# A change to a kernel

A Trainium2 kernel in raw Bass. Each change is traced through the code before it is run; then its result is given, and at the end why.

## The inputs

From the reference program:

~~~python
kernel_name = 'mk_xattn_ffn_d1_seqx_r2_5da952'
~~~

The reference program's inputs, by name, type and shape:

~~~text
x: float32 [16, 512, 512]
ctx_2048: float32 [16, 512, 1024]
mask_BxS2_if0: int32 [16, 512]
L0_xattn_W_in: float32 [512, 512]
L0_xattn_b_in: float32 [512]
L0_xattn_g_res: float32 [512]
L0_xattn_g_init: float32 [1024]
L0_ffn_W_r: float32 [512, 512]
L0_ffn_W_k: float32 [512, 512]
L0_ffn_W_v: float32 [512, 512]
L0_ffn_mu_r: float32 [512]
L0_ffn_mu_k: float32 [512]
~~~

## The kernel

This version passes the check below. Parts that the changes do not touch are left out, as marked.

~~~python
import math
from contextlib import ExitStack
import numpy as np
import concourse.bass as bass
from concourse import mybir
F32 = mybir.dt.float32
F32R = mybir.dt.float32r
BF16 = mybir.dt.bfloat16
I32 = mybir.dt.int32
U32 = mybir.dt.uint32
ALU = mybir.AluOpType
ACT = mybir.ActivationFunctionType
P = 128
LN_EPS = 1e-5
RMS_EPS = 1e-5
EPSILON = 0.001
RING = 3
class Batch:
    def __init__(self, q, off):
        self.q, self.off = q + off // RING if isinstance(q, int) else q, off
        if isinstance(q, int):
            self.off = off % RING
        self.fixed = isinstance(q, int)
        self.slot = off % RING
    def number(self):
        return self.q * RING + self.off
    def plus(self, n):
        return Batch(self.q, self.off + n)
    def round(self):
        return self.q + self.off // RING
    def exists(self, count):
        return not self.fixed or 0 <= self.number() < count
def reached(eng, semaphore, batch, per_batch, done):
    value = batch.number() * per_batch + done
    if isinstance(value, int) and value <= 0:
        return
    eng.wait_ge(semaphore, value)
def hold(eng, passed):
    eng.sem_inc(passed, 1)
def batches(eng, iteration, count):
    rounds = (count - 4) // RING
    for n in range(-1, 1):
        iteration(Batch(0, n))
    with eng.Fori(0, rounds) as q:
        for off in range(1, RING + 1):
            iteration(Batch(q, off))
    for n in range(rounds * RING + 1, count):
        iteration(Batch(0, n))
def decay_powers():
    one = np.float32(1.0)
    dt = np.float32(-math.log(-math.expm1(float(np.float32(-EPSILON)))))
    a = np.float32(math.exp(-float(dt)))
    powers = [one]
    while powers[-1] * a > np.finfo(np.float32).tiny:
        powers.append(powers[-1] * a)
    return [float(p) for p in powers]
def build(nc, x, x_turned, ctx, patch_lens, w_in, b_in, g_res, g_init, w_r, w_k, w_v, mu_r, mu_k, out):
    B, S, D = x.shape
    DG = ctx.shape[2]
    C = D // P
    T = S // P
    H16, W32 = 16, 32
    LAST = B - 1
    SCAN = 3
# ... lines 65 to 67 left out
    with ExitStack() as stack:
        def sb(name, shape, dt=F32):
            return stack.enter_context(nc.sbuf_tensor(name, shape, dt))
        def sem(name):
            return stack.enter_context(nc.semaphore(name))
        def sems(names):
            return [sem(name) for name in names.split()]
        bank = [stack.enter_context(nc.psum_tensor(f"bank{i}", [P, 512], F32)) for i in range(8)]
        mask_rows = nc.dram_tensor("mask_rows", [B, S], F32, kind="Internal").ap()
        s_rows = nc.dram_tensor("s_rows", [S, D], F32, kind="Internal").ap()
# ... lines 78 to 88 left out
        patch_of = sb("patch_of", [P, B, T], U32)
        wt_hi = [sb(f"w{n}_hi", [P, C, D], F32R) for n in "irkv"]
        wt_lo = [sb(f"w{n}_lo", [P, C, D], F32R) for n in "irkv"]
        WIN, WR, WK, WV = range(4)
        ring = [sb(f"ring{i}", [P, T, D]) for i in range(RING)]
        xt = sb("xt", [P, C, S])
        xt_hi, xt_lo = sb("xt_hi", [P, C, S], F32R), sb("xt_lo", [P, C, S], F32R)
        normed = sb("normed", [P, T, D])
        xk_hi, xk_lo = sb("xk_hi", [P, C, S], F32R), sb("xk_lo", [P, C, S], F32R)
        xr_hi, xr_lo = sb("xr_hi", [P, C, S], F32R), sb("xr_lo", [P, C, S], F32R)
        gate = sb("gate", [P, T, D])
        scratch = sb("scratch", [P, 4, S])
        ctx_rows = sb("ctx_rows", [P, DG])
# ... lines 102 to 119 left out
        def f32(ap):
            return ap.bitcast(F32)
        staged = [gate, turned[:, :, 1:S + 1], ring[2], gate]
        lens_loaded, bias_loaded, g_ctx_loaded, mus_loaded, g_loaded = sems("lens_loaded bias_loaded g_ctx_loaded mus_loaded g_loaded")
        w_loaded = [sem(f"w_loaded{i}") for i in range(4)]
        x_loaded = [sem(f"x_loaded{i}") for i in range(RING)]
        xt_loaded, ctx_loaded = sems("xt_loaded ctx_loaded")
        half_ready, ident_ready, average_ready, counts_ready, decay_ready, decay_hi_ready, decay_lo_ready = sems(
            "half_ready ident_ready average_ready counts_ready decay_ready decay_hi_ready decay_lo_ready")
        zero_ready, ones_ready, zeros_ready, s_zeroed, g_ready, mus_ready = sems("zero_ready ones_ready zeros_ready s_zeroed g_ready mus_ready")
        pad_ready, plug_step, index_turned, hots_ready, mask_counted, mask_copied, mask_stored, mask_loaded = sems(
            "pad_ready plug_step index_turned hots_ready mask_counted mask_copied mask_stored mask_loaded")
        plug_turned, patches_ready, table_ready = sems("plug_turned patches_ready table_ready")
        g_applied, w_averaged, w_centred = sems("g_applied w_averaged w_centred")
        w_hi_ready, w_lo_ready = ([sem(f"w{n}_{part}_ready") for n in "irkv"] for part in ("hi", "lo"))
        bn_a_done, mv_a_done, v_a_done, rs_a_done, first_half_read = sems("bn_a_done mv_a_done v_a_done rs_a_done first_half_read")
        xt_hi_ready, xt_lo_ready, proj_done, x2_ready = sems("xt_hi_ready xt_lo_ready proj_done x2_ready")
        bn_c_done, mv_c_done, ms_c_done, v_c_done, rs_c_done = sems("bn_c_done mv_c_done ms_c_done v_c_done rs_c_done")
        u_ready, u_hi_ready, u_lo_ready, s_done, s_copied, s_stored, patch_picked, dep_added = sems(
            "u_ready u_hi_ready u_lo_ready s_done s_copied s_stored patch_picked dep_added")
        far_loaded, far_bn, far_mv, far_ms, far_v, far_rs, far_u, far_u_hi, far_u_lo = sems(
            "far_loaded far_bn far_mv far_ms far_v far_rs far_u far_u_hi far_u_lo")
        far_carried, far_s, far_copied, far_stored, far_over = sems("far_carried far_s far_copied far_stored far_over")
        bn_b_done, mv_b_done, v_b_done, rs_b_done, yn_ready, yn_turned, yt_ready = sems(
            "bn_b_done mv_b_done v_b_done rs_b_done yn_ready yn_turned yt_ready")
        carried, mixed, mix_hi_ready, mix_lo_ready = sems("carried mixed mix_hi_ready mix_lo_ready")
        r_done, gate_ready, k_done, relu_ready, square_ready, ka_hi_ready, ka_lo_ready = sems(
            "r_done gate_ready k_done relu_ready square_ready ka_hi_ready ka_lo_ready")
        v_done, gated, out_ready = sems("v_done gated out_ready")
        stored = [sem(f"stored{t}") for t in range(T)]
        dve_passed, pool_passed = sems("dve_passed pool_passed")
        def tile(t):
            return slice(t * P, (t + 1) * P)
        def is_first(b, n=0):
            return b.fixed and b.number() == n
        def is_last(b):
            return b.fixed and b.number() == LAST
        def ka(b):
            return (xt_hi, xt_lo) if is_last(b) else (xr_hi, xr_lo)
        def scan_bank(b):
            return bank[4 + SCAN if is_first(b, 1) else SCAN]
        def first_bank(b, t):
            return bank[4 + t if is_first(b) else t]
        def mix_row(b, i):
            return (1 - i // C if is_last(b) else i // C), i % C
        x_rows = x.rearrange("b (t p) d -> b p t d", p=P)
        xt_rows = x_turned.rearrange("b (c p) s -> b p c s", p=P)
        out_rows = out.rearrange("b (t p) d -> b p t d", p=P)
        def far_count(eng, b):
            n = b.number()
            return (eng.value_load(far_table[0:1, bass.ds(n, 1)], min_val=0, max_val=1),
                    eng.value_load(far_table[0:1, bass.ds(n + B, 1)], min_val=0, max_val=B - 1))
        SHIFTS = [1 << k for k in range(S.bit_length() - 1)]
        PAD = S // 2
        INDEX_STEP = len(SHIFTS) + 4
        PLUG_STEP = INDEX_STEP + 3 + 2
        block = stack.enter_context(nc.Block())
        @block.sync
        def _(sp):
            def load_w(w, rows):
                sp.dma_start(staged[w][:, :, :], rows.rearrange("(c p) d -> p c d", p=P)).then_inc(w_loaded[w], 16)
            def load_x(b):
                sp.dma_start(ring[b.slot][:, :, :], x_rows[b.number()]).then_inc(x_loaded[b.slot], 16)
            def load_xt(b):
                sp.dma_start(xt[:, :, :], xt_rows[b.number()]).then_inc(xt_loaded, 16)
            def load_ctx(b):
                sp.dma_start(ctx_rows[:, :], ctx[b.number(), 0:P, :]).then_inc(ctx_loaded, 16)
            sp.dma_start(lens[0][:, PAD:PAD + S], patch_lens).then_inc(lens_loaded, 16)
            load_w(WIN, w_in)
            load_xt(Batch(0, 0))
            load_ctx(Batch(0, 0))
            load_x(Batch(0, 0))
            load_w(WR, w_r)
            sp.wait_ge(mask_copied, 1)
            sp.dma_start(mask_rows.rearrange("b (h w) -> h b w", w=W32),
                         mask.rearrange("h (b w) -> h b w", w=W32)).then_inc(mask_stored, 16)
            sp.wait_ge(mask_stored, 16)
            sp.dma_start(mask_b, mask_rows).then_inc(mask_loaded, 16)
            reached(sp, xt_lo_ready, Batch(0, 0), 2, 2)
            load_xt(Batch(0, 1))
            reached(sp, s_stored, Batch(0, 0), 16, 16)
            load_x(Batch(0, 1))
            reached(sp, far_over, Batch(0, 0), 1, 1)
            load_ctx(Batch(0, 1))
            reached(sp, dep_added, Batch(0, 0), T * 16, T * 16)
            load_w(WK, w_k)
            sp.wait_ge(w_lo_ready[WIN], C)
            load_w(WV, w_v)
            def iteration(b):
                new = b.plus(2)
                if new.exists(B) and not is_first(new, 1):
                    reached(sp, dep_added, new.plus(-1), T * 16, T * 16)
                    reached(sp, xt_lo_ready, new.plus(-1), 2, 2)
                    load_xt(new)
                    reached(sp, out_ready, b.plus(-1), T, T)
                    if is_first(new, 2):
                        sp.wait_ge(w_lo_ready[WK], C)
                    load_x(new)
                    reached(sp, far_over, new.plus(-1), 1, 1)
                    load_ctx(new)
                if b.exists(B):
                    for t in range(T):
                        reached(sp, out_ready, b, T, t + 1)
                        sp.dma_start(out_rows[b.number(), :, t, :], gate[:, t, :]).then_inc(stored[t], 16)
            batches(sp, iteration, B)
            for t in range(T):
                sp.wait_ge(stored[t], 16 * B)
        @block.gpsimd
        def _(pool):
            nc.gpsimd.memset(scanned[:, :], 0.0).then_inc(zeros_ready, 1)
            for n in range(2):
                nc.gpsimd.memset(lens[n][:, 0:PAD], 0).then_inc(pad_ready, 1)
            nc.gpsimd.memset(half[:, :], -0.5).then_inc(half_ready, 1)
            nc.gpsimd.memset(average[:, :], 1.0 / D).then_inc(average_ready, 1)
            nc.gpsimd.memset(ident[:, :], 0.0).then_inc(ident_ready, 1)
            pool.wait_ge(ident_ready, 1)
            nc.gpsimd.affine_select(out=ident[:, :], in_=ident[:, :], compare_op=ALU.not_equal, fill=1.0, base=0,
                                    pattern=[[-1, P]], channel_multiplier=1).then_inc(ident_ready, 1)
            nc.gpsimd.iota(count_i[:, :], pattern=[[1, W32]], base=0, channel_multiplier=0).then_inc(counts_ready, 1)
            def make_decay():
                nc.gpsimd.memset(decay[:, :, :], 0.0).then_inc(decay_ready, 1)
                steps = 1
                for k, value in enumerate(powers):
                    for which, base in ((0, 0), (1, P)):
                        pool.wait_ge(decay_ready, max(steps - 1, 1))
                        nc.gpsimd.affine_select(out=decay[:, which, :], in_=decay[:, which, :],
                                                compare_op=ALU.not_equal, fill=value, base=base - k,
                                                pattern=[[1, P]], channel_multiplier=-1).then_inc(decay_ready, 1)
                        steps += 1
            def root_a(b):
                reached(pool, v_a_done, b, 1, 1)
                reached(pool, x2_ready, b.plus(-1), T, T)
                nc.gpsimd.tensor_tensor(rs_a[:, :, 0], v_a[:, b.slot, :], half[:, :], ALU.pow).then_inc(rs_a_done, 1)
            def root_b(b):
                reached(pool, v_b_done, b, 1, 1)
                reached(pool, yn_ready, b.plus(-1), T, T)
                nc.gpsimd.tensor_tensor(rs_b[:, :, 0], v_b[:, :, 0], half[:, :], ALU.pow).then_inc(rs_b_done, 1)
            def root_c(b):
                reached(pool, v_c_done, b, 1, 1)
                reached(pool, u_ready, b.plus(-1), 1, 1)
                nc.gpsimd.tensor_tensor(rs_c[:, :], v_c[:, 1:2], half[:, 0:1], ALU.pow).then_inc(rs_c_done, 1)
            def far(b):
                n = far_count(pool, b)
                with pool.If(n[0] > 0):
                    for c in range(1, T):
                        done = n[1] * (T - 1) + c
                        if c == 1:
                            reached(pool, u_ready, b, 1, 1)
                        else:
                            pool.wait_ge(far_u, done - 1)
                        hold(pool, pool_passed)
                        pool.dma_start(ctx_rows[:, :], ctx[b.number(), c * P:(c + 1) * P, :]).then_inc(far_loaded, 16)
                        pool.wait_ge(far_v, done)
                        nc.gpsimd.tensor_tensor(rs_c[:, :], v_c[:, 1:2], half[:, 0:1], ALU.pow).then_inc(far_rs, 1)
                        pool.wait_ge(far_copied, done)
                        hold(pool, pool_passed)
                        pool.dma_start(s_rows[c * P:(c + 1) * P, :],
                                       far_scanned[:, :]).then_inc(far_stored, 16)
                        pool.wait_ge(far_stored, done * 16)
                        hold(pool, pool_passed)
            def add_patches(b):
# ... lines 281 to 288 left out
                for t in range(T):
                    pool.indirect_dma_start(ring[b.slot][:, t, :], None, s_rows[:, :],
                                            bass.IndirectOffsetOnAxis(ap=patch_now[:, t:t + 1], axis=0),
                                            compute_op=ALU.add).then_inc(dep_added, 16)
            def iteration(b):
                nxt, new = b.plus(1), b.plus(2)
# ... lines 295 to 321 left out
        def _(pe):
            def product(where, lhs_hi, lhs_lo, rhs_hi, rhs_lo, start, stop):
                nc.tensor.matmul(where, lhs_hi, rhs_hi, start=start, stop=False)
                nc.tensor.matmul(where, lhs_hi, rhs_lo, start=False, stop=False)
                return nc.tensor.matmul(where, lhs_lo, rhs_hi, start=False, stop=stop)
            def project_tile(b, t, c):
                last = product(first_bank(b, t)[:, :], xt_hi[:, c, tile(t)], xt_lo[:, c, tile(t)],
                               wt_hi[WIN][:, c, :], wt_lo[WIN][:, c, :], c == 0, c == C - 1)
                if c == C - 1:
                    last.then_inc(proj_done, 1)
                elif is_first(b) and c == C // 2 - 1 and t == T - 1:
                    last.then_inc(first_half_read, 1)
            def project(b):
                for t in range(T):
                    reached(pe, yt_ready, b.plus(-1), T, t + 1)
                    if t == 0:
                        reached(pe, xt_lo_ready, b, 2, 2)
                    for c in range(C):
                        project_tile(b, t, c)
            def scan(b):
                reached(pe, u_lo_ready, b, 1, 1)
                product(scan_bank(b)[:, :], decay_hi[:, 0, :], decay_lo[:, 0, :], u_hi[:, :], u_lo[:, :],
                        True, True).then_inc(s_done, 1)
            def far(b):
                n = far_count(pe, b)
                with pe.If(n[0] > 0):
                    for c in range(1, T):
                        done = n[1] * (T - 1) + c
                        if c > 1:
                            pe.wait_ge(far_copied, done - 1)
                        else:
                            reached(pe, s_copied, b, 1, 1)
                        product(scan_bank(b)[:, :], decay_hi[:, 1, :], decay_lo[:, 1, :], u_hi[:, :], u_lo[:, :],
                                True, False).then_inc(far_carried, 1)
                        pe.wait_ge(far_u_lo, done)
                        product(scan_bank(b)[:, :], decay_hi[:, 0, :], decay_lo[:, 0, :], u_hi[:, :], u_lo[:, :],
                                False, True).then_inc(far_s, 1)
            def gate_product(b):
                order = [(t, c) for t in range(T) for c in range(C)]
                if is_first(b):
                    order = [(t, c) for c in range(C) for t in range(T)]
                for t, c in order:
                    if c == 0:
                        reached(pe, gated, b.plus(-1), T, t + 1)
                    if t == 0:
                        reached(pe, mix_lo_ready, b, 2 * C, c + 1 + (C if is_last(b) else 0))
                        if is_first(b):
                            pe.wait_ge(w_lo_ready[WR], C)
                    last = product(bank[4 + t][:, :], xr_hi[:, c, tile(t)], xr_lo[:, c, tile(t)],
                                   wt_hi[WR][:, c, :], wt_lo[WR][:, c, :], c == 0, c == C - 1)
                    if c == C - 1:
                        last.then_inc(r_done, 1)
            def key_product(b):
                for m in range(C):
                    if is_first(b):
                        pe.wait_ge(w_lo_ready[WK], C)
                    if is_last(b):
                        reached(pe, yt_ready, b, T, T)
                    else:
                        reached(pe, x2_ready, b.plus(1), T, m + 1)
                    for c in range(C):
                        if m == 0:
                            reached(pe, mix_lo_ready, b, 2 * C, c + 1 + (0 if is_last(b) else C))
                        last = product(bank[m][:, :], wt_hi[WK][:, c, tile(m)], wt_lo[WK][:, c, tile(m)],
                                       xk_hi[:, c, :], xk_lo[:, c, :], c == 0, c == C - 1)
                    last.then_inc(k_done, 1)
            def value_product(b, t, first, last):
                ka_hi, ka_lo = ka(b)
                if first == 0:
                    reached(pe, gate_ready, b, T, t + 1)
                    if is_first(b) and t == 0:
                        pe.wait_ge(w_lo_ready[WV], C)
                for m in range(first, last):
                    if t == 0:
                        reached(pe, ka_lo_ready, b, C, m + 1)
                    done = product(bank[4 + t][:, :], ka_hi[:, m, tile(t)], ka_lo[:, m, tile(t)],
                                   wt_hi[WV][:, m, :], wt_lo[WV][:, m, :], m == 0, m == C - 1)
                if last == C:
                    done.then_inc(v_done, 1)
            def turn(b):
                for t in range(T):
                    reached(pe, yn_ready, b, T, t + 1)
                    if b.plus(-1).exists(B):
                        reached(pe, relu_ready, b.plus(-1), C, t + 1)
                    if t == SCAN and b.plus(1).exists(B):
                        reached(pe, s_copied, b.plus(1), 1, 1)
                        reached(pe, far_over, b.plus(1), 1, 1)
                    for c in range(C):
                        last = nc.tensor.transpose(first_bank(b, t)[:, tile(c)], normed[:, t, c * P:(c + 1) * P],
                                                   ident[:, :])
                    last.then_inc(yn_turned, 1)
            def iteration(b):
                nxt, new = b.plus(1), b.plus(2)
                if is_first(nxt):
                    first_steps(new)
                    return
                if nxt.exists(B) and not is_first(nxt, 1):
                    project(nxt)
                if b.exists(B) and not is_last(b):
                    gate_product(b)
                    key_product(b)
                    if is_last(nxt):
                        turn(nxt)
                    value_product(b, 0, 0, C - 1)
                    value_product(b, 1, 0, C - 1)
                    value_product(b, 0, C - 1, C)
                    value_product(b, 1, C - 1, C)
                if is_last(b):
                    key_product(b)
                    gate_product(b)
                    for t in range(T):
                        value_product(b, t, 0, C)
                if new.exists(B):
                    scan(new)
                    far(new)
                if b.exists(B) and not is_last(b):
                    for t in range(2, T):
                        value_product(b, t, 0, C)
                if nxt.exists(B) and not is_last(nxt):
                    turn(nxt)
            def first_steps(b):
                reached(pe, far_over, b.plus(-1), 1, 1)
                for c in range(C):
                    reached(pe, xt_lo_ready, b, 2, c // 2 + 1)
                    for t in range(T - 1):
                        project_tile(b, t, c)
                reached(pe, x2_ready, b.plus(-1), T, T)
                scan(b)
                far(b)
                turn(b.plus(-1))
                for c in range(C):
                    project_tile(b, T - 1, c)
            def average_chunk(c):
                pe.wait_ge(g_applied, c + 1)
                return nc.tensor.matmul(bank[2][:, :], average[:, :], staged[WIN][:, c, :], start=c == 0, stop=c == C - 1)
            pe.wait_ge(average_ready, 1)
            for c in range(C // 2):
                average_chunk(c)
            pe.wait_ge(ident_ready, 2)
            pe.wait_ge(plug_step, INDEX_STEP)
            for j in range(T):
                last = nc.tensor.transpose(bank[1][:, j * B:(j + 1) * B], index_f[:, tile(j)], ident[0:B, 0:B])
            last.then_inc(index_turned, 1)
            for c in range(C // 2, C):
# ... lines 466 to 468 left out
            for n in range(B):
                for j in range(T):
                    last = nc.tensor.matmul(bank[0][0:H16, n * W32:(n + 1) * W32], high_hot[:, j * B + n, :],
                                            low_hot[:, j * B + n, :], start=j == 0, stop=j == T - 1)
            last.then_inc(mask_counted, 1)
            pe.wait_ge(decay_lo_ready, 1)
            scan(Batch(0, 0))
            for c in range(C):
                reached(pe, xt_lo_ready, Batch(0, 0), 2, c // 2 + 1)
                pe.wait_ge(w_lo_ready[WIN], c + 1)
                for t in range(T):
                    project_tile(Batch(0, 0), t, c)
                    if c == 0 and t == 1:
                        pe.wait_ge(plug_step, PLUG_STEP)
                        for j in range(T):
                            nc.tensor.transpose(bank[0][:, j * B:(j + 1) * B], plug_b[:, tile(j)], ident[0:B, 0:B])
                        nc.tensor.matmul(bank[1][0:1, 0:B], plug_b[:, S - 1:S], ident[0:B, 0:B], start=True,
                                         stop=True).then_inc(plug_turned, 1)
                if c == 2:
# ... lines 488 to 491 left out
        def _(act):
            def copy(to, of):
                return nc.scalar.activation(to, of, ACT.Copy)
            def weight_hi(w):
                for c in range(C):
                    if w == WIN:
                        act.wait_ge(w_centred, c + 1)
                    else:
                        act.wait_ge(w_loaded[w], 16)
                    copy(wt_hi[w][:, c, :], staged[w][:, c, :]).then_inc(w_hi_ready[w], 1)
            def x_hi(b, n):
                reached(act, xt_loaded, b, 16, 16)
                if is_first(b, 1) and n == 0:
                    act.wait_ge(first_half_read, 1)
                else:
                    reached(act, proj_done, b.plus(-1), T, T)
                copy(xt_hi[:, 2 * n:2 * n + 2, :], xt[:, 2 * n:2 * n + 2, :]).then_inc(xt_hi_ready, 1)
            def u_high(b):
                reached(act, u_ready, b, 1, 1)
                reached(act, far_over, b.plus(-1), 1, 1)
                reached(act, s_done, b.plus(-1), 1, 1)
                copy(u_hi[:, :], u[:, :]).then_inc(u_hi_ready, 1)
            def store_scan(b):
                reached(act, s_copied, b, 1, 1)
                reached(act, dep_added, b.plus(-1), T * 16, T * 16)
                act.dma_start(s_rows[0:P, :], scanned[:, :]).then_inc(s_stored, 16)
            def carry(b, i):
                which, c = mix_row(b, i)
                if i >= 2:
                    reached(act, mixed, b, 2 * C, i - 1)
                nc.scalar.activation(scratch[:, i % 2, :], turned[:, c, 0:S], ACT.Copy,
                                     scale=mus[:, 2 + which, c:c + 1]).then_inc(carried, 1)
# ... lines 524 to 540 left out
            def gates(b):
                for t in range(T):
                    reached(act, r_done, b, T, t + 1)
                    reached(act, stored[t], b, 16, 0)
                    if is_first(b):
                        act.wait_ge(w_lo_ready[WV], C)
                    nc.scalar.activation(gate[:, t, :], bank[4 + t][:, :], ACT.Sigmoid).then_inc(gate_ready, 1)
            def squares(b):
                for m in range(C):
                    reached(act, k_done, b, C, m + 1)
                    if m == 0:
                        reached(act, mix_lo_ready, b, 2 * C, 2 * C)
                    if m >= 2:
                        reached(act, ka_lo_ready, b, C, m - 1)
                    nc.scalar.activation(scratch[:, m % 2, :], bank[m][:, :], ACT.Relu).then_inc(relu_ready, 1)
                    reached(act, relu_ready, b, C, m + 1)
                    nc.scalar.activation(scratch[:, 2 + m % 2, :], scratch[:, m % 2, :], ACT.Square).then_inc(square_ready, 1)
                    reached(act, square_ready, b, C, m + 1)
                    copy(ka(b)[0][:, m, :], scratch[:, 2 + m % 2, :]).then_inc(ka_hi_ready, 1)
            def turned_out(b):
                for t in range(T):
                    reached(act, yn_turned, b, T, t + 1)
                    if t == 0:
                        reached(act, mix_lo_ready, b.plus(-1), 2 * C, 2 * C)
                        if is_first(b):
                            act.wait_ge(w_lo_ready[WR], C)
                    copy(turned[:, :, 1 + t * P:1 + (t + 1) * P],
                         first_bank(b, t)[:, :].rearrange("p (c n) -> p c n", c=C)).then_inc(yt_ready, 1)
# ... lines 569 to 611 left out
            for n in range(1, T):
                act.dma_start(s_rows[tile(n), :], scanned[:, :]).then_inc(s_zeroed, 16)
            act.wait_ge(g_loaded, 16)
            act.wait_ge(w_loaded[WIN], 16)
# ... lines 616 to 631 left out
        def _(dve):
            steps = [0]
            def step(instruction):
                instruction.then_inc(plug_step, 1)
                steps[0] += 1
                dve.wait_ge(plug_step, steps[0])
            def low(to, whole, high):
                return nc.vector.tensor_tensor(to, whole, high, ALU.subtract)
            def u_low(b):
                reached(dve, u_hi_ready, b, 1, 1)
                low(u_lo[:, :], u[:, :], f32(u_hi[:, :])).then_inc(u_lo_ready, 1)
            def scan_out(b):
                reached(dve, s_done, b, 1, 1)
                reached(dve, s_stored, b, 16, 0)
                nc.vector.tensor_tensor(scanned[:, :], scan_bank(b)[:, :], bias[:, :], ALU.add).then_inc(s_copied, 1)
            def x_lo(b, n):
                reached(dve, xt_hi_ready, b, 2, n + 1)
                low(xt_lo[:, 2 * n:2 * n + 2, :], xt[:, 2 * n:2 * n + 2, :],
                    f32(xt_hi[:, 2 * n:2 * n + 2, :])).then_inc(xt_lo_ready, 1)
            def weight_lo(w, first=0, last=C):
                for c in range(first, last):
                    dve.wait_ge(w_hi_ready[w], c + 1)
                    low(wt_lo[w][:, c, :], staged[w][:, c, :], f32(wt_hi[w][:, c, :])).then_inc(w_lo_ready[w], 1)
            def add_out(b, t):
                reached(dve, gated, b, T, t + 1)
                nc.vector.tensor_tensor(gate[:, t, :], gate[:, t, :], ring[b.slot][:, t, :], ALU.add).then_inc(out_ready, 1)
            def statistics_a(b, t):
                dve.wait_ge(x_loaded[b.slot], (b.round() + 1) * 16)
                nc.vector.bn_stats(bn_a[:, t, :], ring[b.slot][:, t, :]).then_inc(bn_a_done, 1)
            def stats_a(b, first=0):
                for t in range(first, T):
                    statistics_a(b, t)
                reached(dve, bn_a_done, b, T, T)
                hold(dve, dve_passed)
                for t in range(T):
                    nc.vector.bn_aggr(mv_a[:, t, :], bn_a[:, t, :]).then_inc(mv_a_done, 1)
                reached(dve, mv_a_done, b, T, T)
                nc.vector.tensor_scalar(v_a[:, b.slot, :], mv_a[:, :, 1], 1.0 + RMS_EPS, RMS_EPS * LN_EPS,
                                        ALU.mult, ALU.add).then_inc(v_a_done, 1)
            def stats_c(b):
                reached(dve, ctx_loaded, b, 16, 16)
                for h in range(2):
                    nc.vector.bn_stats(bn_c[:, 6 * h:6 * h + 6], ctx_rows[:, h * D:(h + 1) * D]).then_inc(bn_c_done, 1)
                reached(dve, bn_c_done, b, 2, 2)
                hold(dve, dve_passed)
                nc.vector.bn_aggr(mv_c[:, :], bn_c[:, :]).then_inc(mv_c_done, 1)
                reached(dve, mv_c_done, b, 1, 1)
                nc.vector.scalar_tensor_tensor(v_c[:, 0:1], mv_c[:, 0:1], mv_c[:, 0:1], mv_c[:, 1:2],
                                               ALU.mult, ALU.add).then_inc(ms_c_done, 1)
                reached(dve, ms_c_done, b, 1, 1)
                nc.vector.tensor_scalar(v_c[:, 1:2], v_c[:, 0:1], RMS_EPS, None, ALU.add).then_inc(v_c_done, 1)
            def scan_input(b):
                reached(dve, rs_c_done, b, 1, 1)
                reached(dve, u_lo_ready, b.plus(-1), 1, 1)
                nc.vector.scalar_tensor_tensor(u[:, :], ctx_rows[:, 0:D], rs_c[:, :], g_ctx[:, :],
                                               ALU.mult, ALU.mult).then_inc(u_ready, 1)
            def far(b):
                n = far_count(dve, b)
                with dve.If(n[0] > 0):
                    for c in range(1, T):
                        done = n[1] * (T - 1) + c
                        dve.wait_ge(far_loaded, done * 16)
                        for h in range(2):
                            nc.vector.bn_stats(bn_c[:, 6 * h:6 * h + 6], ctx_rows[:, h * D:(h + 1) * D]).then_inc(far_bn, 1)
                        dve.wait_ge(far_bn, done * 2)
                        hold(dve, dve_passed)
                        nc.vector.bn_aggr(mv_c[:, :], bn_c[:, :]).then_inc(far_mv, 1)
                        dve.wait_ge(far_mv, done)
                        nc.vector.scalar_tensor_tensor(v_c[:, 0:1], mv_c[:, 0:1], mv_c[:, 0:1], mv_c[:, 1:2],
                                                       ALU.mult, ALU.add).then_inc(far_ms, 1)
                        dve.wait_ge(far_ms, done)
                        nc.vector.tensor_scalar(v_c[:, 1:2], v_c[:, 0:1], RMS_EPS, None, ALU.add).then_inc(far_v, 1)
                        dve.wait_ge(far_rs, done)
                        nc.vector.scalar_tensor_tensor(u[:, :], ctx_rows[:, 0:D], rs_c[:, :], g_ctx[:, :],
                                                       ALU.mult, ALU.mult).then_inc(far_u, 1)
                        dve.wait_ge(far_u, done)
                        dve.wait_ge(far_carried, done)
                        nc.vector.tensor_copy(u_hi[:, :], u[:, :]).then_inc(far_u_hi, 1)
                        dve.wait_ge(far_u_hi, done)
                        low(u_lo[:, :], u[:, :], f32(u_hi[:, :])).then_inc(far_u_lo, 1)
                        dve.wait_ge(far_s, done)
                        if c > 1:
                            dve.wait_ge(far_stored, (done - 1) * 16)
                        nc.vector.tensor_tensor(far_scanned[:, :], scan_bank(b)[:, :], bias[:, :],
                                                ALU.add).then_inc(far_copied, 1)
                    dve.wait_ge(far_copied, n[1] * (T - 1) + T - 1)
                    hold(dve, dve_passed)
            def mix(b, i):
                which, c = mix_row(b, i)
                reached(dve, carried, b, 2 * C, i + 1)
                nc.vector.scalar_tensor_tensor(scratch[:, 2 + i % 2, :], turned[:, c, 1:S + 1],
                                               mus[:, which, c:c + 1], scratch[:, i % 2, :],
                                               ALU.mult, ALU.add).then_inc(mixed, 1)
            def mix_low(b, i):
                which, c = mix_row(b, i)
                reached(dve, mix_hi_ready, b, 2 * C, i + 1)
                hi, lo = ((xr_hi, xr_lo), (xk_hi, xk_lo))[which]
                low(lo[:, c, :], scratch[:, 2 + i % 2, :], f32(hi[:, c, :])).then_inc(mix_lo_ready, 1)
            def mixing(b, first, last):
                for i in range(first, last):
                    if i == 0:
                        reached(dve, yt_ready, b, T, T)
                        reached(dve, ka_lo_ready, b.plus(-1), C, C)
                    if i >= 2:
                        reached(dve, mix_lo_ready, b, 2 * C, i - 1)
                    mix(b, i)
                    if i >= 1:
                        mix_low(b, i - 1)
                if last == 2 * C:
                    mix_low(b, last - 1)
            def add_x(b, t):
                reached(dve, proj_done, b, T, t + 1)
                if t == 0:
                    reached(dve, dep_added, b, T * 16, T * 16)
                    reached(dve, rs_a_done, b, 1, 1)
                nc.vector.scalar_tensor_tensor(ring[b.slot][:, t, :], first_bank(b, t)[:, :], rs_a[:, t, :],
                                               ring[b.slot][:, t, :], ALU.mult, ALU.add).then_inc(x2_ready, 1)
            def stats_b(b):
                for t in range(T):
                    reached(dve, x2_ready, b, T, t + 1)
                    nc.vector.bn_stats(bn_b[:, t, :], ring[b.slot][:, t, :]).then_inc(bn_b_done, 1)
                reached(dve, bn_b_done, b, T, T)
                hold(dve, dve_passed)
                for t in range(T):
                    nc.vector.bn_aggr(mv_b[:, t, :], bn_b[:, t, :]).then_inc(mv_b_done, 1)
                reached(dve, mv_b_done, b, T, T)
                nc.vector.tensor_scalar(v_b[:, :, 0], mv_b[:, :, 1], LN_EPS, None, ALU.add).then_inc(v_b_done, 1)
            def norm_b(b):
                reached(dve, rs_b_done, b, 1, 1)
                reached(dve, yn_turned, b.plus(-1), T, T)
                for t in range(T):
                    nc.vector.tensor_scalar(normed[:, t, :], ring[b.slot][:, t, :], mv_b[:, t, 0:1], rs_b[:, t, :],
                                            ALU.subtract, ALU.mult).then_inc(yn_ready, 1)
            def gating(b, t):
                reached(dve, v_done, b, T, t + 1)
                reached(dve, gate_ready, b, T, t + 1)
                nc.vector.tensor_tensor(gate[:, t, :], bank[4 + t][:, :], gate[:, t, :], ALU.mult).then_inc(gated, 1)
            def ka_low(b, m):
                ka_hi, ka_lo = ka(b)
                reached(dve, ka_hi_ready, b, C, m + 1)
                low(ka_lo[:, m, :], scratch[:, 2 + m % 2, :], f32(ka_hi[:, m, :])).then_inc(ka_lo_ready, 1)
            def iteration(b):
                nxt, new = b.plus(1), b.plus(2)
                if is_first(nxt):
                    for t in range(T):
                        add_x(nxt, t)
                        if t == 0:
                            scan_input(new)
                        if t == 2:
                            u_low(new)
                    stats_b(nxt)
                    scan_out(new)
                    far(new)
                    dve.sem_inc(far_over, 1)
                    norm_b(nxt)
                    stats_a(new, 2)
                    return
                if b.exists(B):
                    mixing(b, C if is_last(b) else 0, 2 * C if is_last(b) else C + 1)
                if is_first(b):
                    weight_lo(WK)
                    weight_lo(WV)
                if nxt.exists(B):
                    add_x(nxt, 0)
                    add_x(nxt, 1)
                if b.exists(B) and not is_last(b):
                    mixing(b, C + 1, 2 * C - 1)
                if nxt.exists(B):
                    add_x(nxt, 2)
                if b.exists(B) and not is_last(b):
                    mixing(b, 2 * C - 1, 2 * C)
                if nxt.exists(B):
                    add_x(nxt, 3)
                    stats_b(nxt)
                if is_first(b):
# ... lines 807 to 821 left out
                    dve.sem_inc(far_over, 1)
                    add_out(b, 0)
                    add_out(b, 1)
                    gating(b, 2)
                    gating(b, 3)
                    add_out(b, 2)
                    add_out(b, 3)
                    return
                if new.exists(B):
                    stats_a(new)
                    stats_c(new)
                if nxt.exists(B):
                    norm_b(nxt)
                for m in range(C):
                    if b.exists(B):
                        ka_low(b, m)
                    if new.exists(B):
                        if m in (1, 2):
                            x_lo(new, m - 1)
                        if m == 2:
                            scan_input(new)
                if is_last(nxt):
                    mixing(nxt, 0, C)
                if new.exists(B):
                    u_low(new)
                if b.exists(B):
                    gating(b, 0)
                    gating(b, 1)
                if new.exists(B):
                    scan_out(new)
                    far(new)
                    dve.sem_inc(far_over, 1)
                if b.exists(B):
                    add_out(b, 0)
                    add_out(b, 1)
                    gating(b, 2)
                    gating(b, 3)
                    add_out(b, 2)
                    add_out(b, 3)
            dve.wait_ge(lens_loaded, 16)
            dve.wait_ge(pad_ready, 2)
            here, there = lens
            for shift in SHIFTS:
                step(nc.vector.tensor_tensor(there[:, PAD:PAD + S], here[:, PAD:PAD + S],
                                             here[:, PAD - shift:PAD + S - shift], ALU.add))
                here, there = there, here
            step(nc.vector.tensor_scalar(index_f, here[:, PAD:PAD + S], -1.0, None, ALU.add))
            step(nc.vector.tensor_scalar(index_s, index_f, 0.0, float(S), ALU.is_lt, ALU.mult))
            step(nc.vector.tensor_tensor(index_s, index_f, index_s, ALU.add))
            step(nc.vector.tensor_scalar(index_f, index_s, -1.0, float(2 * S - 1), ALU.max, ALU.min))
            assert steps[0] == INDEX_STEP
            dve.wait_ge(counts_ready, 1)
            dve.wait_ge(index_turned, 1)
            step(nc.vector.tensor_copy(index_i[:, 0, :], bank[1][:, 0:T * B]))
            step(nc.vector.tensor_scalar(index_i[:, 1, :], index_i[:, 0, :], 5, None, ALU.arith_shift_right))
            step(nc.vector.tensor_scalar(index_i[:, 2, :], index_i[:, 0, :], W32 - 1, None, ALU.bitwise_and))
            nc.vector.tensor_tensor(high_hot, index_i[:, 1, :].unsqueeze(2).to_broadcast([P, T * B, H16]),
                                    count_i[:, 0:H16].unsqueeze(1).to_broadcast([P, T * B, H16]),
                                    ALU.is_equal).then_inc(hots_ready, 1)
            nc.vector.tensor_tensor(low_hot, index_i[:, 2, :].unsqueeze(2).to_broadcast([P, T * B, W32]),
                                    count_i[:, :].unsqueeze(1).to_broadcast([P, T * B, W32]),
                                    ALU.is_equal).then_inc(hots_ready, 1)
            stats_c(Batch(0, 0))
            dve.wait_ge(mask_counted, 1)
            nc.vector.tensor_scalar(mask, bank[0][0:H16, :], 1.0, None, ALU.min).then_inc(mask_copied, 1)
            dve.wait_ge(g_ready, 1)
            scan_input(Batch(0, 0))
# ... lines 889 to 891 left out
            for c in range(C):
                nc.vector.tensor_tensor(staged[WIN][:, c, :], staged[WIN][:, c, :], bank[2][:, :],
                                        ALU.subtract).then_inc(w_centred, 1)
                if c == 0:
                    u_low(Batch(0, 0))
                if c == 0:
                    x_lo(Batch(0, 0), 0)
                else:
                    weight_lo(WIN, c - 1, c)
                if c == 1:
# ... lines 902 to 908 left out
            dve.wait_ge(ones_ready, 1)
            step(nc.vector.tensor_tensor_scan(sums_b, ones_b, mask_b, 0.0, ALU.mult, ALU.add))
            step(nc.vector.tensor_scalar(plug_b, sums_b, -1.0, 0.0, ALU.add, ALU.max))
            assert steps[0] == PLUG_STEP
            statistics_a(Batch(0, 0), 0)
            dve.wait_ge(plug_turned, 1)
            nc.vector.tensor_copy(patch_of[:, :, :],
                                  bank[0][:, 0:T * B].rearrange("p (t b) -> p b t", b=B)).then_inc(patches_ready, 1)
            step(nc.vector.tensor_scalar(far_f[:, 0, :], bank[1][0:1, 0:B], float(P), None, ALU.is_ge))
            step(nc.vector.tensor_tensor_scan(far_f[:, 1, :], ones_b[0:1, 0:B], far_f[:, 0, :], 0.0, ALU.mult, ALU.add))
            step(nc.vector.tensor_tensor(far_f[:, 2, :], far_f[:, 1, :], far_f[:, 0, :], ALU.subtract))
            nc.vector.tensor_copy(far_table[:, 0:B], far_f[:, 0, :]).then_inc(table_ready, 1)
# ... lines 921 to 925 left out
            dve.wait_ge(mus_loaded, 32)
            nc.vector.tensor_scalar(mus[:, 2:4, :], mus[:, 0:2, :], -1.0, 1.0, ALU.mult, ALU.add).then_inc(mus_ready, 1)
            dve.wait_ge(mus_ready, 1)
            dve.wait_ge(zero_ready, 1)
# ... lines 930 to 936 left out
_INS = ["x", "ctx_2048", "mask_BxS2_if0", "L0_xattn_W_in", "L0_xattn_b_in", "L0_xattn_g_res", "L0_xattn_g_init",
        "L0_ffn_W_r", "L0_ffn_W_k", "L0_ffn_W_v", "L0_ffn_mu_r", "L0_ffn_mu_k"]
_TURNED = {"L0_xattn_W_in", "L0_ffn_W_r", "L0_ffn_W_k", "L0_ffn_W_v"}
def layouts(inputs):
    arrays = {}
    for name in _INS:
        a = np.asarray(inputs[name])
        arrays[f"in_{name}"] = np.ascontiguousarray(a.T if name in _TURNED else a)
        if name == "x":
            arrays["in_x_turned"] = np.ascontiguousarray(a.transpose(0, 2, 1))
    return arrays
def kernel(**inputs):
    import concourse.bacc as bacc
    from concourse.bass_utils import run_bass_kernel_spmd
    nc = bacc.Bacc("TRN2", target_bir_lowering=False, num_devices=1)
    arrays = layouts(inputs)
    args = [nc.dram_tensor(name, a.shape, mybir.dt.from_np(a.dtype), kind="ExternalInput").ap()
            for name, a in arrays.items()]
    args.append(nc.dram_tensor("out_0", arrays["in_x"].shape, F32, kind="ExternalOutput").ap())
    build(nc, *args)
    r = run_bass_kernel_spmd(nc, [arrays], core_ids=[0])
    return r.results[0]["out_0"]
~~~

## The check

Each version is built for the chip and then run in the instruction-level simulator with its race detector on. The run must end, and the outputs must be finite and agree with the reference within bounds. A version can fail by a data race, a semaphore race, a deadlock, NaN or inf, wrong values, a read of memory that it has not written, or a refusal by the build. The simulator fills memory that was never written with NaN and refuses most reads of bytes that still belong to an earlier tile. The race detector takes semaphore waits and drains, with what follows from them, as order. Queue order serves between TensorE's matmuls and transposes, except in the row-tile case below; on another engine it does not order a compute instruction's write after an earlier compute instruction's read, whatever the distance. It also counts as data races, when nothing orders them, two engines on one PSUM bank and 32-partition quadrant, reads included; two matmuls from different row tiles of one tiling mode into one bank and quadrant; and two Pool instructions in which different Q7 cores both read or both write the same 16 partitions, the cores being counted from each operand's start partition. A wait on an engine's compute instruction covers its earlier compute instructions. Most reads of SBUF or PSUM bytes last written under another tensor's name are refused, padding included.

## Change 1, to the kernel above

~~~diff
--- before.py
+++ after.py
@@ -147,6 +147,8 @@
             "r_done gate_ready k_done relu_ready square_ready ka_hi_ready ka_lo_ready")
         v_done, gated, out_ready = sems("v_done gated out_ready")
         stored = [sem(f"stored{t}") for t in range(T)]
+        half_v_done, half_gated, half_out = sems("half_v_done half_gated half_out")
+        half_stored = [sem(f"half_stored{h}") for h in range(2)]
         dve_passed, pool_passed = sems("dve_passed pool_passed")
         def tile(t):
             return slice(t * P, (t + 1) * P)
@@ -160,6 +162,8 @@
             return bank[4 + SCAN if is_first(b, 1) else SCAN]
         def first_bank(b, t):
             return bank[4 + t if is_first(b) else t]
+        def half_tile(h):
+            return slice(h * D // 2, (h + 1) * D // 2)
         def mix_row(b, i):
             return (1 - i // C if is_last(b) else i // C), i % C
         x_rows = x.rearrange("b (t p) d -> b p t d", p=P)
@@ -218,12 +222,19 @@
                     reached(sp, far_over, new.plus(-1), 1, 1)
                     load_ctx(new)
                 if b.exists(B):
-                    for t in range(T):
+                    for t in range(T - 1 if is_last(b) else T):
                         reached(sp, out_ready, b, T, t + 1)
                         sp.dma_start(out_rows[b.number(), :, t, :], gate[:, t, :]).then_inc(stored[t], 16)
+                if is_last(b):
+                    for h in range(2):
+                        sp.wait_ge(half_out, h + 1)
+                        sp.dma_start(out_rows[LAST, :, T - 1, half_tile(h)],
+                                     gate[:, T - 1, half_tile(h)]).then_inc(half_stored[h], 16)
             batches(sp, iteration, B)
             for t in range(T):
-                sp.wait_ge(stored[t], 16 * B)
+                sp.wait_ge(stored[t], 16 * (B - 1 if t == T - 1 else B))
+            for h in range(2):
+                sp.wait_ge(half_stored[h], 16)
         @block.gpsimd
         def _(pool):
             nc.gpsimd.memset(scanned[:, :], 0.0).then_inc(zeros_ready, 1)
@@ -398,6 +409,14 @@
                                    wt_hi[WV][:, m, :], wt_lo[WV][:, m, :], m == 0, m == C - 1)
                 if last == C:
                     done.then_inc(v_done, 1)
+            def value_halves(b, t):
+                ka_hi, ka_lo = ka(b)
+                reached(pe, gate_ready, b, T, t + 1)
+                for h in range(2):
+                    for m in range(C):
+                        done = product(bank[4 + t][:, half_tile(h)], ka_hi[:, m, tile(t)], ka_lo[:, m, tile(t)],
+                                       wt_hi[WV][:, m, half_tile(h)], wt_lo[WV][:, m, half_tile(h)], m == 0, m == C - 1)
+                    done.then_inc(half_v_done, 1)
             def turn(b):
                 for t in range(T):
                     reached(pe, yn_ready, b, T, t + 1)
@@ -429,8 +448,9 @@
                 if is_last(b):
                     key_product(b)
                     gate_product(b)
-                    for t in range(T):
+                    for t in range(T - 1):
                         value_product(b, t, 0, C)
+                    value_halves(b, T - 1)
                 if new.exists(B):
                     scan(new)
                     far(new)
@@ -766,6 +786,15 @@
                 reached(dve, v_done, b, T, t + 1)
                 reached(dve, gate_ready, b, T, t + 1)
                 nc.vector.tensor_tensor(gate[:, t, :], bank[4 + t][:, :], gate[:, t, :], ALU.mult).then_inc(gated, 1)
+            def half_outs(b, t):
+                reached(dve, gate_ready, b, T, t + 1)
+                for h in range(2):
+                    dve.wait_ge(half_v_done, h + 1)
+                    nc.vector.tensor_tensor(gate[:, t, half_tile(h)], bank[4 + t][:, half_tile(h)], gate[:, t, half_tile(h)],
+                                            ALU.mult).then_inc(half_gated, 1)
+                    dve.wait_ge(half_gated, h + 1)
+                    nc.vector.tensor_tensor(gate[:, t, half_tile(h)], gate[:, t, half_tile(h)], ring[b.slot][:, t, half_tile(h)],
+                                            ALU.add).then_inc(half_out, 1)
             def ka_low(b, m):
                 ka_hi, ka_lo = ka(b)
                 reached(dve, ka_hi_ready, b, C, m + 1)
@@ -855,6 +884,10 @@
                     add_out(b, 0)
                     add_out(b, 1)
                     gating(b, 2)
+                if is_last(b):
+                    add_out(b, 2)
+                    half_outs(b, 3)
+                elif b.exists(B):
                     gating(b, 3)
                     add_out(b, 2)
                     add_out(b, 3)
~~~

### Trace

1. The diff, hunk by hunk.
 - Semaphores: `half_v_done`, `half_gated`, `half_out` and the pair `half_stored`, five more.
 - `half_tile(h)`: a column slice `h * D // 2 : (h + 1) * D // 2`.
 - Sync queue: for the last batch the per-tile store covers t = 0..T-2, and tile T-1 goes out as two half stores. The end waits change to match.
 - TensorE, `value_halves`: two accumulation groups into `bank[4 + t]`, each `half_v_done` +1.
 - TensorE, `iteration`: the last batch runs `value_product` for T-1 tiles, then `value_halves(b, T - 1)`.
 - VectorE, `half_outs`: per half, a multiply out of `bank[4 + t]` into `gate`, then an add of `ring`.
 - VectorE, tail of `iteration`: for the last batch `add_out(b, 2)` and `half_outs(b, 3)` replace `gating(b, 3)` and two `add_out` calls.

2. Sizes. `first_bank(b, t)` is rearranged with `c=C` into P-wide columns over 512, so C = 4 and D = 512. `turn` and the mask code use four tiles, and `gating(b, 3)` is the last tile, so T = 4. `half_tile(0)` is 0:256 and `half_tile(1)` is 256:512. `bank[4 + 3]` is bank 7, shape [128, 512] fp32, one full 2 KiB bank. The two halves are disjoint columns of the same bank, on all four quadrants.

3. Semaphore supply. The printed lists add up to about 112 names. Five more gives about 117, plus whatever the omitted lines add, against the 256 on the core that the Trainium skill's overview gives, of which some are reserved. Nothing on the printed lines goes over the limit.

4. Sync side. With b = LAST, `reached(sp, out_ready, b, T, t + 1)` waits for 4·LAST + 1, + 2 and + 3. Earlier batches give 4·LAST, and `add_out` for tiles 0, 1, 2 gives the other three. The half stores wait `half_out` ≥ 1 and ≥ 2, which `half_outs` supplies. `stored[3]` receives 16 for each batch 0..B-2, so the end wait of 16·(B-1) is met, and `stored[0..2]` reach 16·B. Each `half_stored[h]` has one DMA and one wait for 16. In `gates`, `reached(act, stored[t], b, 16, 0)` for LAST needs 16·LAST = 16·(B-1), also met. Does any other printed wait need the last batch's fourth `out_ready`? `load_x` waits on `b.plus(-1)` and only where batch b + 2 exists, so it never names LAST. The counts close.

5. `v_done` and `gated` in the last batch. `value_product` for t = 0, 1, 2 gives 4·LAST + 3, and `gating` waits for at most that. `gated` reaches 4·LAST + 3, which `add_out(b, 2)` needs. The only printed wait on `gated` by TensorE is for `b.plus(-1)`. The Pool iteration is partly left out, so its waits cannot be read here. No hang appears on printed lines.

6. Branching on VectorE. For b inside the `Fori`, `b.fixed` is false, so `is_last(b)` is false and the `elif b.exists(B)` arm runs the old order. For the batch -1, `is_last` is false and `exists` is false. The first batch returns earlier in its own branch. The arms cover each batch once.

7. Inputs of `value_halves`. `gate_ready` ≥ 4·LAST + 4 means ScalarE's Sigmoid has read bank 7, so TensorE's overwrite follows that read. The `ka_lo_ready` waits are in `value_product(b, 0, 0, C)`, earlier on the same TensorE queue, so all four chunks of `ka` are ready. `wt_hi[WV]` and `wt_lo[WV]` were waited for in the first batch. The slice `[:, m, 0:256]` is a unit-step moving operand and the output fits one bank, so each matmul is legal.

8. Accumulation across halves. Half 1 opens with `start` at m == 0, and the Trainium skill's PSUM page says that such a matmul clears the written-bits of the whole bank on the quadrants it writes, not the data. Is half 0 still open then? No: its last product, m = 3, precedes in the TensorE stream, and matmuls complete in program order. The values of half 0 stay. That suspicion closes.

9. VectorE in place. For h = 0 the multiply writes `gate[:, 3, 0:256]`, `half_gated` reaches 1, and `dve.wait_ge(half_gated, h + 1)` comes before the add reads it. `half_out` is raised by the add, and the store waits for it. For h = 1 the columns differ. The `ring` tile 3 was last written by `add_x`, long before on the same engine, and earlier waits cover it. No hazard on SBUF here.

10. PSUM sharing between the two engines. Run the last batch. TensorE issues twelve matmuls for h = 0 into bank 7 columns 0:256; the last carries `done.then_inc(half_v_done, 1)`, value 1. The loop `for h in range(2)` has no wait inside it, so the twelve matmuls of h = 1 into `bank[7][:, 256:512]` follow at once.
 VectorE: `dve.wait_ge(half_v_done, h + 1)` with h = 0 passes at 1, then the multiply reads `bank[4 + t][:, half_tile(0)]`, bank 7.
 Does anything order this read against the h = 1 matmuls? TensorE waits on nothing that VectorE raises after half 0: neither `half_gated` nor `half_out` is waited on by TensorE. VectorE's wait is for 1, not 2, so it does not cover the h = 1 matmuls. Both engines are on bank 7 across all four quadrants. Disjoint columns do not help: the Trainium skill's PSUM page states that a TensorE write and a VectorE read in one bank and quadrant collide even on different columns, and that the guard has to go by bank and quadrant. The check counts that as a data race.

11. The second half. For h = 1 the wait is for 2, raised by the last matmul of all, so that read is ordered. Tiles 0..2 are in banks 4..6 and are read after their whole group. Only the half 0 read is exposed.

12. Weighing. The counts, branches, written-bits and in-place steps close. The unordered pair in step 10 follows from the semaphores alone, so it stands on every schedule: VectorE's half 0 multiply against TensorE's half 1 matmuls in bank 7. No earlier fault was found on the printed lines. The forecast is a data race of the PSUM bank kind, met in the last batch.

Verdict before the run: it fails with a data race (chance of passing: 4 in 100).

### Result

The version failed with a data race.

~~~text
PsumBankConflict: PSUM bank conflict (core 0): DVE READ(bank7) and the earlier PE WRITE(bank7) both use PSUM bank 7, partitions 0-31, and nothing orders them: the earlier instruction is PE instruction #3465 and engine DVE is only synchronized with PE instructions through #3453.
Prior Instruction I-3632 :  PE Matmult out=[dt.float32@bank7_set+256:[[512, 128], [1, 256]]] in=[dt.float32r@wv_hi_set+1792:[[2048, 128], [1, 256]], dt.float32r@xt_lo_set+1920:[[2048, 128], [1, 128]]] start_tensor_calc=False stop_tensor_calc=True tile_size=(128, 128) tile_position=(0, 0)  update:S[half_v_done]++1
Current Instruction I-6472 : DVE TensorTensor wait:S[half_v_done]>=1 out=[dt.float32@gate_set+1536:[[2048, 128], [1, 256]]] in=[dt.float32@bank7_set:[[512, 128], [1, 256]], dt.float32@gate_set+1536:[[2048, 128], [1, 256]]] op=AluOpType.mult  update:S[half_gated]++1
~~~

## Trying a fix

Step 10 found it: DVE's half 0 multiply waits for `half_v_done` 1 (PE #3453), while PE #3465, the last half 1 matmul, writes bank 7 unordered. The halves need separate banks; a TensorE wait on `half_gated` would serialize them.

~~~diff
--- before.py
+++ after.py
@@ -165,4 +165,6 @@
         def half_tile(h):
             return slice(h * D // 2, (h + 1) * D // 2)
+        def half_bank(t, h):
+            return bank[t if h else 4 + t]
         def mix_row(b, i):
             return (1 - i // C if is_last(b) else i // C), i % C
@@ -415,5 +417,5 @@
                 for h in range(2):
                     for m in range(C):
-                        done = product(bank[4 + t][:, half_tile(h)], ka_hi[:, m, tile(t)], ka_lo[:, m, tile(t)],
+                        done = product(half_bank(t, h)[:, half_tile(h)], ka_hi[:, m, tile(t)], ka_lo[:, m, tile(t)],
                                        wt_hi[WV][:, m, half_tile(h)], wt_lo[WV][:, m, half_tile(h)], m == 0, m == C - 1)
                     done.then_inc(half_v_done, 1)
@@ -791,5 +793,5 @@
                 for h in range(2):
                     dve.wait_ge(half_v_done, h + 1)
-                    nc.vector.tensor_tensor(gate[:, t, half_tile(h)], bank[4 + t][:, half_tile(h)], gate[:, t, half_tile(h)],
+                    nc.vector.tensor_tensor(gate[:, t, half_tile(h)], half_bank(t, h)[:, half_tile(h)], gate[:, t, half_tile(h)],
                                             ALU.mult).then_inc(half_gated, 1)
                     dve.wait_ge(half_gated, h + 1)
~~~

Half 1 moves to bank 3, so the half 0 read of bank 7 meets no TensorE write. Reusing bank 3 is the new risk: its last reader is the Relu at m = 3, and TensorE's earlier `ka_lo_ready` wait for all C chunks covers that through `ka_hi_ready`. No later batch projects, scans or turns there. Semaphore counts stay unchanged; only a second fault in the half stores could remain. Chance of passing: 91 in 100.

The patched version passed the check.

The run confirms the forecast under the race detector; the patched version was not run on a chip. The patch cures the fault and adds no wait: the half 0 read may still overlap half 1's matmuls, and the split stores remain. It gives up no part of the change, and takes bank 3 for half 1 in the last batch. The printed lines show no other split tile to mend. That the left-out lines hold no later use of bank 3 was assumed by the try; the pass settles that for the check.

## Why change 1 failed

The guard goes by bank and quadrant, not by address: the Trainium skill's PSUM page says so, and the message pairs a read of columns 0:256 of bank 7 with a write of columns 256:512. Before the change, `gating` waited for `v_done`, raised by the last matmul of the tile's whole group, so no TensorE write to that bank was left to meet the read.

On a chip the same overlap can harm: the page measures TensorE writes against VectorE reads at disjoint columns as `PSUM_COLLISION`, with status 1004 and mostly wrong reads. This kernel was not run there.

The trace in hindsight. The forecast was right, and by the real cause; step 10 decided it. Step 5 rested in part on the left-out Pool iteration, and step 3 on an approximate semaphore total. The patched version keeps the new semaphores, stores and branches, so its pass settles for the check the doubts about counts, hangs and in-place `gate` in steps 3 to 6 and 9. Step 8's question, `start` clearing bits in a shared bank, no longer arises there, since the halves have separate banks; the failing run, which had both in one bank, reported the race and no values.

To carry over. When one PSUM tile's product is split so that VectorE or ScalarE reads the first part while TensorE writes the rest, check that the parts lie in different banks or different 32-partition quadrants, or that a wait orders the read against the later matmuls; disjoint columns do not suffice.
